# A change to a kernel

A Trainium2 kernel in raw Bass. Each change is traced through the code before it is run; then its result is given, and at the end why.

## The inputs

From the reference program:

~~~python
kernel_name = 'mk_gnn_resnorm_d1_gnn_r8_608c05'
~~~

The reference program's inputs, by name, type and shape:

~~~text
x: float32 [6250, 256]
src: int32 [200000]
dst: int32 [200000]
L0_gnn_W_gc: float32 [256, 256]
L0_gnn_b_gc: float32 [256]
L0_gnn_W_res: float32 [256, 256]
L0_gnn_b_res: float32 [256]
L0_gnn_Wg: float32 [256, 64]
L0_gnn_bg: float32 [64]
L0_gnn_w1: float32 [64, 256, 512]
L0_gnn_b1: float32 [64, 512]
L0_gnn_w2: float32 [64, 512, 256]
L0_gnn_b2: float32 [64, 256]
L0_gnn_gamma: float32 [256]
L0_gnn_beta: float32 [256]
~~~

## The kernel

This version passes the check below. Parts that the changes do not touch are left out, as marked.

~~~python
import concourse.bass as bass
from concourse import mybir
from contextlib import ExitStack
F32 = mybir.dt.float32
BF16 = mybir.dt.bfloat16
I32 = mybir.dt.int32
U32 = mybir.dt.uint32
I16 = mybir.dt.int16
ALU = mybir.AluOpType
ACT = mybir.ActivationFunctionType
AX = mybir.AxisListType
P = 128
N, D, EDGES = 6250, 256, 200000
H, EX, TOPK, CAP = 512, 64, 2, 1024
BN_EPS = LN_EPS = 1e-5
NT = -(-N // P)
LAST = N - (NT - 1) * P
NPAD = NT * P
EB = -(-EDGES // (P * P))
EFULL = EDGES // P
ETAIL = EDGES - EFULL * P
CPG = 8
COLS = EB * P
GCOLS = COLS // CPG
RING = 6
HOTS = 2
GROUPS = -(-EDGES // (P * CPG))
STEPS = -(-GROUPS // RING)
LASTQ = GROUPS - (STEPS - 1) * RING
HB = 16
HQ = 4
HSTEPS = -(-(-(-EDGES // P)) // (HQ * HB))
SLOTCH = CAP // P
SC = EX * SLOTCH
MAIN = 3
TG = 7
NB = NT // TG
PAD_SRC = NPAD - 1
PAD_DST = 50 * P
UNUSED = 1.0e6
POOL_SCALES = tuple(range(2, NB))
DVE_NORMS = 4
DK, HK = D // P, H // P
def graph_moe_kernel(nc, x, src, dst, W_gc, b_gc, W_res, b_res, Wg, bg, w1, b1, w2, b2, gamma, beta, out):
    ctx = ExitStack()
    with ctx:
        def sb(name, shape, dt=F32):
            return ctx.enter_context(nc.sbuf_tensor(name, shape, dt))
        def sem(name):
            return ctx.enter_context(nc.semaphore(name))
        table = nc.dram_tensor("table", (NPAD, D), F32, kind="Internal").ap()
        nodes = nc.dram_tensor("nodes", (NPAD, D), F32, kind="Internal").ap()
        y2 = nc.dram_tensor("y2", (TOPK * NPAD, D), F32, kind="Internal").ap()
# ... lines 54 to 65 left out
        wg = sb("wg", [P, DK, EX])
        bias = sb("bias", [P, D])
        bgb = sb("bgb", [P, EX])
        valid = sb("valid", [P, NT])
# ... lines 70 to 111 left out
        junk = sb("junk", [P, TOPK, EX], BF16)
        rk = sb("rk", [P, TOPK])
        rki = sb("rki", [P, 3, TOPK], I32)
        rkf = sb("rkf", [P, 2, TOPK])
        qs = sb("qs", [P, TOPK])
        inval = sb("inval", [P, NT])
        hnum = sb("hnum", [P, TOPK, NT])
        sel = sb("sel", [P, TOPK, SC], BF16)
        lo1 = sb("lo1", [P, TOPK, 2, P], BF16)
        top = sb("top", [P, NT, TOPK])
        rank = sb("rank", [P, NT, TOPK])
        gate = sb("gate", [P, NT, TOPK])
        tok_f = hot_low[:, :, :].rearrange("p j d -> p (j d)")[:, 0:SC]
        tok_t = hot_low[:, :, :].rearrange("p j d -> p (j d)")[:, SC:2 * SC]
        gidx, sidx = slots[:, 0, :], slots[:, 1, :]
        nch_f = sb("nch_f", [1, EX])
        nch_i = sb("nch_i", [1, EX], I32)
        b1r = sel[0:EX, :, :].rearrange("p k s -> p (k s)").bitcast(F32)
        b1T = sb("b1T", [P, HK, EX])
        b1e = sb("b1e", [P, HK])
        w1s = stage[:, 0:2 * DK * H].rearrange("p (b k h) -> p b k h", b=2, k=DK)
        w2s = stage[:, 2 * DK * H:4 * DK * H].rearrange("p (b j d) -> p b j d", b=2, j=HK)
        b2s = stage[:, 4 * DK * H:4 * DK * H + 2 * D].rearrange("p (b d) -> p b d", b=2)
        ybuf = stage[:, 0:4 * TG * D].rearrange("p (b k t d) -> p b k t d", b=2, k=TOPK, t=TG)
        sq = stage[:, 0:2 * TG * D].rearrange("p (b t d) -> p b t d", b=2, t=TG)
        arena = ring_low[:, :, :, :].rearrange("p a b c -> p (a b c)")
        taken_to = [0]
        def piece(n):
            taken_to[0] += n
            return arena[:, taken_to[0] - n:taken_to[0]]
        xg = piece(2 * MAIN * D).rearrange("p (b k d) -> p b k d", b=2, k=MAIN)
        xgT = piece(MAIN * D).rearrange("p (k c r) -> p k c r", k=MAIN, c=DK)
        h1 = piece(MAIN * H).rearrange("p (k j r) -> p k j r", k=MAIN, j=HK)
        outs = piece(2 * MAIN * D).rearrange("p (b k d) -> p b k d", b=2, k=MAIN)
        xgx = piece(D)
        xgTx = piece(D).rearrange("p (c r) -> p c r", c=DK)
        late = hot_low[:, :, :].rearrange("p a b -> p (a b)")
        gb = late[:, 0:2 * D].rearrange("p (a d) -> p a d", a=2)
        h1x = late[:, 2 * D:2 * D + H].rearrange("p (j r) -> p j r", j=HK)
        outx = mS
        mean, var, vroot, scale = xS, yS, tS[:, 0:DK, :].rearrange("p c r -> p (c r)"), tS[:, DK:2 * DK, :].rearrange("p c r -> p (c r)")
        slot_idx = sb("slot_idx", [P, 2, 2, MAIN], I32)
        xtra_idx = sb("xtra_idx", [P, 2], I32)
        stats = srcT[:, 0:TG * 6].rearrange("p (t s) -> p t s", s=6)
        mv = srcT[:, TG * 6:TG * 6 + 2 * NT].rearrange("p (t s) -> p t s", s=2)
        banks = [ctx.enter_context(nc.psum_tensor(f"bank{i}", [P, 512], F32)) for i in range(8)]
        lo_hot = stage[:, 0:HQ * HB * P // 2].bitcast(BF16).rearrange("p (b c n) -> p b c n", b=HQ, c=HB)
        hi0 = HQ * HB * P // 2
        hi_hot = stage[:, hi0:hi0 + HQ * HB * NT // 2].bitcast(BF16).rearrange("p (b c t) -> p b c t", b=HQ, c=HB)
        s0 = 2 * TG * D
        SFX = 656
        sfx = stage[0:1, s0:s0 + 2 * SFX].rearrange("o (a g) -> o a g", a=2)
        code_f = stage[0:1, s0 + 2 * SFX:s0 + 2 * SFX + GCOLS]
        sfx_one = code[:, :].bitcast(F32)
        scaled = stage[:, 0:2 * TG * D].rearrange("p (b t d) -> p b t d", b=2, t=TG)
        ini = sem("ini")
        const_p = sem("const_p")
        const_d = sem("const_d")
        src_loaded, dst_loaded, x_loaded, w_loaded = sem("src_loaded"), sem("dst_loaded"), sem("x_loaded"), sem("w_loaded")
        srch_f, dst_f = sem("srch_f"), sem("dst_f")
        tr_done, tr_copied = sem("tr_done"), sem("tr_copied")
        hi_diff, lo_ready, hi_ready, hist_mm = sem("hi_diff"), sem("lo_ready"), sem("hi_ready"), sem("hist_mm")
        mm_tr, mm_red, mm_row, nb_done = sem("mm_tr"), sem("mm_red"), sem("mm_row"), sem("nb_done")
        deg_ready, deg_sqrt, rs_ready = sem("deg_ready"), sem("deg_sqrt"), sem("rs_ready")
        h_ready = sem("h_ready")
        table_buf = [sem("table_buf0"), sem("table_buf1")]
        acc_zero = sem("acc_zero")
        code_ready = sem("code_ready")
        idx_ready = sem("idx_ready")
        gath = [sem(f"gath{q}") for q in range(RING)]
        hot_ready, group_mm, acc_added = sem("hot_ready"), sem("group_mm"), sem("acc_added")
        lo_rep, high_ones = sem("lo_rep"), sem("high_ones")
        hotx_ready, groupx_mm = sem("hotx_ready"), sem("groupx_mm")
        nd_recip, nd_root = sem("nd_recip"), sem("nd_root")
        nd_deg, nd_sqrt, nd_in, nd_tr, nd_t = sem("nd_deg"), sem("nd_sqrt"), sem("nd_in"), sem("nd_tr"), sem("nd_t")
        nd_proj, nd_y, nd_yst, nd_ytr, nd_yt, nd_logit = (sem("nd_proj"), sem("nd_y"), sem("nd_yst"), sem("nd_ytr"),
                                                          sem("nd_yt"), sem("nd_logit"))
        nd_pick, nd_rank, nd_sel, nd_slot = sem("nd_pick"), sem("nd_rank"), sem("nd_sel"), sem("nd_slot")
        y2_zeroed = sem("y2_zeroed")
        nd_stored = sem("nd_stored")
        slots_mm, tokens_clear, slots_ready = sem("slots_mm"), sem("tokens_clear"), sem("slots_ready")
        tables_done, gb_in, gap_ready, exp_ready = sem("tables_done"), sem("gb_in"), sem("gap_ready"), sem("exp_ready")
        b1_t = sem("b1_t")
        w1_in, w2_in, b2_in = ([sem(f"{w}_in{par}") for par in range(2)] for w in ("w1", "w2", "b2"))
        gathered = [[sem(f"gathered{par}{k}") for k in range(MAIN)] for par in range(2)]
        scattered = [[sem(f"scattered{par}{k}") for k in range(MAIN)] for par in range(2)]
        row_copied = sem("row_copied")
        slot_copied, tokens_t, tokens_s = sem("slot_copied"), sem("tokens_t"), sem("tokens_s")
        l1_done = [sem(f"l1_done{k}") for k in range(MAIN)]
        l2_done = [sem(f"l2_done{k}") for k in range(MAIN)]
        h1_ready, out_ready = sem("h1_ready"), sem("out_ready")
        xtra_copied, xtra_gathered, xtra_t, xtra_s = sem("xtra_copied"), sem("xtra_gathered"), sem("xtra_t"), sem("xtra_s")
        xtra_l1, xtra_h, xtra_l2, xtra_out, xtra_scattered = (sem("xtra_l1"), sem("xtra_h"), sem("xtra_l2"), sem("xtra_out"),
                                                              sem("xtra_scattered"))
        xtra_all, pool_starts = sem("xtra_all"), sem("pool_starts")
        y2_in = [sem("y2_in0"), sem("y2_in1")]
        combined, mean_mm, centered, squared, sq_used, var_mm = (sem("combined"), sem("mean_mm"), sem("centered"),
                                                                 sem("squared"), sem("sq_used"), sem("var_mm"))
        var_ready, var_sqrt, lnvar_ready, lnvar_sqrt = sem("var_ready"), sem("var_sqrt"), sem("lnvar_ready"), sem("lnvar_sqrt")
        scale_ready, pool_scaled, roots_ready, normed_d = sem("scale_ready"), sem("pool_scaled"), sem("roots_ready"), sem("normed_d")
        xbeta, normed, stored = sem("xbeta"), sem("normed"), sem("stored")
        def nth(e, par):
            return e // 2 if isinstance(e, int) else (e - par) // 2
        def landed(e, par):
            return nth(e, par) * 16 + 16
        def prior_scatter(e, par):
            return nth(e, par) * 16
        def out_bank(k):
            return banks[6 + k % 2][:, 0:D]
        def ring(q):
            return ring_low[:, q, :, :] if q < RING // 2 else ring_high[:, q - RING // 2, :, :]
        block = ctx.enter_context(nc.Block())
        T_BANKS = (4, 5, 6, 7)
        NTR = -(-EB // 4)
        LISTS = 3
        def group_code(eng, g):
            return eng.value_load(code[0:1, bass.ds(g, 1)], min_val=0, max_val=(1 << 24) - 1)
        def field(eng, c, k):
            return nc.s_assert_within(eng.snap((c >> (6 * k)) & 63), 0, NT if k > 1 else NT - 1,
                                      skip_runtime_bounds_check_because="the tables hold tiles below NT")
        def a_tile(t):
            return nc.s_assert_within(t, 0, NT - 1, skip_runtime_bounds_check_because="the codes hold tiles below NT")
        DEPTH = 3
        def ticks_of_group(eng, c, tick):
            before = field(eng, c, 2)
            now = field(eng, c, 3)
            with eng.If(now > before):
                i = a_tile(before)
                def behind(k, stage):
                    with eng.If(i > k - 1):
                        stage(nc.s_assert_within(i - k, 0, NT - 1 - k,
                                                 skip_runtime_bounds_check_because="the branch holds it above zero"))
                tick(i, behind)
        def last_ticks(eng, tick):
            i = field(eng, group_code(eng, GROUPS - 1), 3)
            with eng.If(i < NT):
                with eng.Fori(i, NT) as t:
                    t = a_tile(t)
                    def behind(k, stage):
                        with eng.If(t > k - 1):
                            stage(nc.s_assert_within(t - k, 0, NT - 1 - k,
                                                     skip_runtime_bounds_check_because="the branch holds it above zero"))
                    tick(t, behind)
            for t in range(NT, NT + DEPTH):
                def behind(k, stage):
                    if t - k < NT:
                        stage(t - k)
                tick(None, behind)
        def inv_sqrt(dve, r, s, d):
            dve.reciprocal(r, s)
            dve.drain()
            dve.tensor_tensor(s, r, r, ALU.mult)
            dve.drain()
            dve.tensor_tensor(s, s, d, ALU.mult)
            dve.drain()
            dve.tensor_scalar(s, s, -0.5, 1.5, ALU.mult, ALU.add)
            dve.drain()
            dve.tensor_tensor(r, r, s, ALU.mult)
        @block.sync
        def _(sp):
            sp.wait_ge(ini, 1)
            for raw, edges, loaded in ((raw_src, src, src_loaded), (raw_dst, dst, dst_loaded)):
                nb = EB - 1
                sp.dma_start(raw[:, 0:nb, :], edges[0:nb * P * P].rearrange("(b r e) -> r b e", r=P, e=P)).then_inc(loaded, 16)
                r = EFULL - nb * P
                sp.dma_start(raw[0:r, nb, :], edges[nb * P * P:EFULL * P].rearrange("(r e) -> r e", e=P)).then_inc(loaded, 16)
                sp.dma_start(raw[r:r + 1, nb, 0:ETAIL], edges[EFULL * P:EDGES].rearrange("(r e) -> r e", r=1)).then_inc(loaded, 16)
            sp.dma_start(xs[:, 0:NT - 1, :], x[0:(NT - 1) * P, :].rearrange("(t p) d -> p t d", p=P)).then_inc(x_loaded, 16)
            sp.dma_start(xs[0:LAST, NT - 1, :], x[(NT - 1) * P:N, :]).then_inc(x_loaded, 16)
            sp.dma_start(wgc[:, :, :], W_gc.rearrange("(k p) n -> p k n", p=P)).then_inc(w_loaded, 16)
            sp.dma_start(wres[:, :, :], W_res.rearrange("(k p) n -> p k n", p=P)).then_inc(w_loaded, 16)
            sp.dma_start(wg[:, :, :], Wg.rearrange("(k p) n -> p k n", p=P)).then_inc(w_loaded, 16)
            sp.dma_start(bias[:, :], b_gc.partition_broadcast(P)).then_inc(w_loaded, 16)
            sp.dma_start(yS[:, :], b_res.partition_broadcast(P)).then_inc(w_loaded, 16)
            sp.dma_start(bgb[:, :], bg.partition_broadcast(P)).then_inc(w_loaded, 16)
            sp.dma_start(b1r[:, :], b1).then_inc(w_loaded, 16)
            y2v = y2.rearrange("(p r) d -> p (r d)", p=P)
            with sp.Fori(0, TOPK * NPAD // P // 2) as i:
                sp.dma_start(y2v[:, bass.ds(i * (2 * D), 2 * D)], zeros[:, :]).then_inc(y2_zeroed, 16)
            sp.wait_ge(mm_red, 1)
            sp.dma_start(rng[0:1, 0, :], rng_f[:, 0, :]).then_inc(mm_row, 16)
# ... lines 293 to 297 left out
            def weights(e, par, first):
                if not first:
                    for k in range(MAIN):
                        sp.wait_ge(l1_done[k], e - 1)
                sp.dma_start(w1s[:, par, :, :], w1[bass.ds(e, 1), :, :].rearrange("o (k p) h -> p (o k) h", p=P)).then_inc(w1_in[par], 16)
                if not first:
                    for k in range(MAIN):
                        sp.wait_ge(l2_done[k], e - 1)
                    sp.wait_ge(out_ready, MAIN * e - MAIN)
                sp.dma_start(w2s[:, par, :, :], w2[bass.ds(e, 1), :, :].rearrange("o (j p) d -> p (o j) d", p=P)).then_inc(w2_in[par], 16)
                sp.dma_start(b2s[:, par, :], b2[bass.ds(e, 1), :].rearrange("o d -> (o d)").partition_broadcast(P)).then_inc(b2_in[par], 16)
# ... lines 309 to 321 left out
            for k in range(MAIN):
                sp.wait_ge(l2_done[k], EX)
            sp.wait_ge(out_ready, MAIN * EX)
            y2t = y2.rearrange("(k t p) d -> p k t d", k=TOPK, p=P)
            for g in range(NB):
# ... lines 327 to 330 left out
            for g in range(NB):
                sp.wait_ge(normed, g + 1)
                if g == NB - 1:
                    sp.wait_ge(normed_d, 1)
                full = TG if g < NB - 1 else TG - 1
                r = g * TG * P
                sp.dma_start(out[r:r + full * P, :].rearrange("(t p) d -> p t d", p=P), acc[:, g * TG:g * TG + full, 0:D]).then_inc(stored, 16)
# ... lines 338 to 340 left out
        def _(pool):
# ... lines 342 to 356 left out
            def hist(i, first):
                for q in range(HQ):
                    if not first:
                        pool.wait_ge(hist_mm, i * HQ + (q - HQ + 1))
                    pool.tensor_tensor(hi_hot[:, q, :, :],
                                       iota_f[:, 0:NT].unsqueeze(1).to_broadcast([P, HB, NT]),
                                       hiT[:, bass.ds((i * HQ + q) * HB, HB)].unsqueeze(2).to_broadcast([P, HB, NT]),
                                       ALU.subtract).then_inc(hi_diff, 1)
# ... lines 365 to 373 left out
            def start():
                pool.sem_inc(pool_starts, 1)
            for q in range(2):
                pool.wait_ge(table_buf[q], 16 * ((NB + 1 - q) // 2))
            def gather(it, first, final=False):
                for q in range(LASTQ if final else RING):
                    if first and q == RING // 2:
                        pool.wait_ge(code_ready, 1)
# ... lines 382 to 402 left out
            def load_slots(e, par, first):
                if not first:
                    pool.wait_ge(tokens_t, e - 1)
                    start()
                pool.tensor_copy(slot_idx[:, par, 0, :], gidx[:, bass.ds(e * SLOTCH, MAIN)]).then_inc(slot_copied, 1)
                pool.wait_ge(slot_copied, e + 1)
                start()
                for k in range(MAIN):
                    pool.indirect_dma_start(
                        out=xg[:, par, k, :], out_offset=None, in_=nodes[:, :],
                        in_offset=bass.IndirectOffsetOnAxis(ap=slot_idx[:, par, 0, k:k + 1], axis=0),
                        bounds_check=last_node, oob_is_err=False).then_inc(gathered[par][k], 16)
            def store_slots(e, par, first):
# ... lines 416 to 422 left out
                for k in range(MAIN):
                    pool.wait_ge(out_ready, e * MAIN + (k + 1))
                    start()
                    pool.indirect_dma_start(
# ... lines 427 to 430 left out
            pool.reg_mov(nextra, 0)
            def extra_chunks(e, nch):
                with pool.If(nch > MAIN):
                    with pool.Fori(MAIN, nch) as k:
                        col = nc.s_assert_within(e * SLOTCH + k, 0, SC - 1,
                                                 skip_runtime_bounds_check_because="no expert has more than SLOTCH chunks")
# ... lines 437 to 454 left out
            def chunks_of(e):
                return pool.value_load(nch_i[0:1, bass.ds(e, 1)], min_val=1, max_val=SLOTCH)
            def expert(e, par, first, ahead=True):
                extra_chunks(e, chunks_of(e))
                if ahead:
                    load_slots(e + 2, par, False)
                store_slots(e, par, first)
# ... lines 462 to 481 left out
        def _(act):
            n = 0
            for which in range(LISTS):
                target = (loT, hiT, dstT)[which]
                for c in range(NTR):
                    w = min(4, EB - 4 * c) * P
                    act.wait_ge(tr_done, n + 1)
                    act.activation(target[:, c * 512:c * 512 + w], banks[T_BANKS[n % 4]][:, 0:w], ACT.Copy).then_inc(tr_copied, 1)
                    n += 1
            def hist(i, first):
                for q in range(HQ):
                    if not first:
                        act.wait_ge(hist_mm, i * HQ + (q - HQ + 1))
                    act.activation(lo_hot[:, q, :, :],
                                   loT[:, bass.ds((i * HQ + q) * HB, HB)].unsqueeze(2).to_broadcast([P, HB, P]),
                                   ACT.Copy).then_inc(lo_rep, 1)
            act.wait_ge(srch_f, 2)
            hist(0, True)
            with act.Fori(1, HSTEPS) as i:
                hist(i, False)
            act.wait_ge(deg_ready, 1)
            act.activation(tmp[:, :], deg[:, :], ACT.Sqrt).then_inc(deg_sqrt, 1)
            act.sem_inc(nd_stored, 16)
            act.sem_inc(nd_yst, 1)
            act.wait_ge(b1_t, 1)
            act.activation(b1T[:, :, :], banks[3][:, 0:HK * EX], ACT.Copy)
            act.drain()
            act.wait_ge(code_ready, 1)
            def indices(it, q, first):
                if not first:
                    act.wait_ge(gath[q], it * (16 * CPG))
                act.activation(ring_idx[:, q, :], srcT[:, bass.ds((it * RING + q) * CPG, CPG)], ACT.Copy).then_inc(idx_ready, 1)
            def tick(i, behind):
                if i is not None:
                    act.wait_ge(nd_deg, i + 1)
                    act.activation(mS[:, :], acc[:, bass.ds(i, 1), 0:D], ACT.Copy)
                    act.activation(xS[:, :], xs[:, bass.ds(i, 1), :], ACT.Copy).then_inc(nd_in, 1)
                    act.activation(tmp[:, bass.ds(i, 1)], deg[:, bass.ds(i, 1)], ACT.Sqrt).then_inc(nd_sqrt, 1)
                def transposed_y(t):
                    act.wait_ge(nd_ytr, t + 1)
                    act.activation(ytS[:, :, :], banks[5][:, 0:D], ACT.Copy).then_inc(nd_yt, 1)
                behind(1, transposed_y)
                if i is not None:
                    act.wait_ge(nd_tr, i + 1)
                    act.activation(tS[:, :, :], banks[3][:, :], ACT.Copy).then_inc(nd_t, 1)
                def keep_y(t):
                    act.wait_ge(nd_y, t + 1)
                    act.dma_start(nodes[bass.ds(t * P, P), :], yS[:, :]).then_inc(nd_stored, 16)
                    act.activation(acc[:, bass.ds(t, 1), 0:D], yS[:, :], ACT.Copy).then_inc(nd_yst, 1)
                behind(1, keep_y)
                if i is not None:
                    r, d, s = rs[:, bass.ds(i, 1)], deg[:, bass.ds(i, 1)], tmp[:, bass.ds(i, 1)]
                    act.wait_ge(nd_recip, i + 1)
                    act.activation(s, r, ACT.Square)
                    act.drain()
                    act.activation(s, s, ACT.Identity, scale=d)
                    act.drain()
                    act.activation(s, s, ACT.Copy, scale=-0.5, bias=1.5)
                    act.drain()
                    act.activation(r, s, ACT.Identity, scale=r).then_inc(nd_root, 1)
            LEAD = RING
            for q in range(LEAD):
                indices(0, q, True)
            def step(it, first):
                for q in range(RING):
                    ahead = q + LEAD
                    indices(it + ahead // RING, ahead % RING, first and ahead < RING)
                    ticks_of_group(act, group_code(act, it * RING + q), tick)
            step(0, True)
            with act.Fori(1, STEPS - 1) as it:
                step(it, False)
            it = STEPS - 1
            for q in range(LASTQ):
                ticks_of_group(act, group_code(act, it * RING + q), tick)
            last_ticks(act, tick)
            act.wait_ge(gap_ready, 1)
            act.activation(gate[:, :, 1], gate[:, :, 1], ACT.Exp).then_inc(exp_ready, 1)
            nextra = act.alloc_register("act_nextra")
            act.reg_mov(nextra, 0)
            def expert(e, first):
                act.drain()
                act.activation(b1e[:, :], b1T[:, :, bass.ds(e, 1)], ACT.Copy)
                act.drain()
                nch = act.value_load(nch_i[0:1, bass.ds(e, 1)], min_val=1, max_val=SLOTCH)
                with act.If(nch > MAIN):
                    with act.Fori(MAIN, nch) as k:
                        act.reg_add(nextra, nextra, 1)
                        n = act.snap(nextra, min_val=1, max_val=EX * SLOTCH)
                        act.wait_ge(xtra_l1, n)
                        for j in range(HK):
                            last = act.activation(h1x[:, j, :], banks[5][:, j * P:(j + 1) * P], ACT.Gelu,
                                                  bias=b1e[:, j:j + 1])
                        last.then_inc(xtra_h, 1)
                for k in range(MAIN):
                    act.wait_ge(l1_done[k], e + 1)
                    if not first:
                        act.wait_ge(l2_done[k], e)
                    for j in range(HK):
                        last = act.activation(h1[:, k, j, :], banks[2 + k][:, j * P:(j + 1) * P], ACT.Gelu,
                                              bias=b1e[:, j:j + 1])
                    last.then_inc(h1_ready, 1)
            expert(0, True)
            with act.Fori(1, EX) as e:
                expert(e, False)
            for g in range(NB):
                act.wait_ge(centered, g + 1)
                if g >= 2:
                    act.wait_ge(sq_used, g - 1)
                act.activation(sq[:, g % 2, :, :], acc[:, g * TG:(g + 1) * TG, 0:D], ACT.Square).then_inc(squared, 1)
            act.wait_ge(var_ready, 1)
            act.activation(vroot[:, :], var[:, :], ACT.Sqrt).then_inc(var_sqrt, 1)
            def normalise(g):
                act.wait_ge(roots_ready, g + 1)
                for t in range(TG if g < NB - 1 else TG - DVE_NORMS):
                    tile = g * TG + t
                    last = act.activation(acc[:, tile, 0:D], acc[:, tile, 0:D], ACT.Identity, bias=deg[:, tile:tile + 1],
                                          scale=rs[:, tile:tile + 1])
                last.then_inc(normed, 1)
            for g in range(NB):
                act.wait_ge(lnvar_ready, g + 1)
                act.activation(tmp[:, g * TG:(g + 1) * TG], deg[:, g * TG:(g + 1) * TG], ACT.Sqrt).then_inc(lnvar_sqrt, 1)
                if g:
                    normalise(g - 1)
            normalise(NB - 1)
        @block.vector
        def _(dve):
            dve.memset(raw_src[:, EB - 1, :], PAD_SRC)
            dve.memset(raw_dst[:, EB - 1, :], PAD_DST)
            dve.memset(xs[:, NT - 1, :], 0.0)
            dve.memset(zeros[:, :], 0.0)
            dve.drain().then_inc(ini, 1)
            dve.memset(ones[:, :], 1.0)
            dve.memset(ones_b[:, :], 1.0)
            dve.memset(taken[:, :], 0.0)
            dve.memset(valid[:, :], 1.0)
            dve.wait_ge(const_p, 6)
            dve.tensor_scalar(ident[:, :], iota_f[:, :], pcol[:, 0:1], None, ALU.is_equal)
            dve.tensor_scalar(tri[:, :], iota_f[:, :], pcol[:, 0:1], None, ALU.is_gt)
            dve.drain()
            dve.tensor_scalar(valid[:, NT - 1:NT], pcol[:, :], float(LAST), None, ALU.is_lt)
            dve.drain()
            dve.tensor_scalar(inval[:, :], valid[:, :], -8192.0, 8192.0, ALU.mult, ALU.add)
            dve.tensor_scalar(ones_last[:, :], ones[:, :], valid[:, NT - 1:NT], None, ALU.mult)
            dve.drain().then_inc(const_d, 1)
            dve.wait_ge(src_loaded, 48)
            s_lo, s_hi = stage[:, 0:COLS].bitcast(I32), stage[:, COLS:2 * COLS].bitcast(I32)
            flat = raw_src[:, :, :].rearrange("p b e -> p (b e)")
            dve.tensor_scalar(s_lo, flat, P - 1, None, ALU.bitwise_and)
            dve.drain()
            dve.tensor_copy(stage[:, 2 * COLS:3 * COLS], s_lo).then_inc(srch_f, 1)
            dve.tensor_scalar(s_hi, flat, 7, None, ALU.arith_shift_right)
            dve.drain()
            dve.tensor_copy(stage[:, 3 * COLS:4 * COLS], s_hi).then_inc(srch_f, 1)
            dve.wait_ge(dst_loaded, 48)
            dstf = srcT[:, :]
            dve.tensor_copy(dstf, raw_dst[:, :, :].rearrange("p b e -> p (b e)")).then_inc(dst_f, 1)
            dve.drain()
            dv = dstf.rearrange("p (b e) -> p b e", e=P)
            dve.tensor_reduce(mnmx[:, 0, :], dv, op=ALU.min, axis=AX.X)
            dve.tensor_reduce(mnmx[:, 1, :], dv, op=ALU.max, axis=AX.X).then_inc(dst_f, 1)
            dve.wait_ge(tr_copied, 2 * NTR)
            def hist(i, first):
                for q in range(HQ):
                    dve.wait_ge(lo_rep, i * HQ + (q + 1))
                    dve.tensor_tensor(lo_hot[:, q, :, :], iota_b[:, :].unsqueeze(1).to_broadcast([P, HB, P]),
                                      lo_hot[:, q, :, :], ALU.is_equal).then_inc(lo_ready, 1)
                    dve.wait_ge(hi_diff, i * HQ + (q + 1))
                    dve.tensor_scalar(hi_hot[:, q, :, :], hi_hot[:, q, :, :], 0.0, None, ALU.is_equal).then_inc(hi_ready, 1)
            hist(0, True)
            with dve.Fori(1, HSTEPS) as i:
                hist(i, False)
            dve.wait_ge(tr_copied, LISTS * NTR)
            dve.scalar_tensor_tensor(srcT[:, :], hiT[:, :], float(P), loT[:, :], ALU.mult, ALU.add)
            dve.wait_ge(hist_mm, HQ * HSTEPS)
            dve.tensor_scalar(deg[:, :], banks[0][:, 0:NT], 1.0, None, ALU.max).then_inc(deg_ready, 1)
            dve.wait_ge(deg_sqrt, 1)
            inv_sqrt(dve, rs[:, :], tmp[:, :], deg[:, :])
            dve.drain().then_inc(rs_ready, 1)
            def scale_nodes(g):
                if g >= 2:
                    dve.wait_ge(table_buf[g % 2], 16 * (g // 2))
                for t in range(TG):
                    tile = g * TG + t
                    last = dve.tensor_scalar(scaled[:, g % 2, t, :], xs[:, tile, :], rs[:, tile:tile + 1], None, ALU.mult)
                last.then_inc(h_ready, 1)
            dve.wait_ge(x_loaded, 32)
            scale_nodes(0)
            scale_nodes(1)
            dve.wait_ge(mm_tr, 1)
            mt = banks[1][0:EB, 0:2 * P].rearrange("p (a g c) -> p a g c", a=2, c=CPG)
            dve.tensor_reduce(rng_f[:, 0, :], mt[:, 0, :, :], op=ALU.min, axis=AX.X)
            dve.tensor_reduce(rng_f[:, 1, :], mt[:, 1, :, :], op=ALU.max, axis=AX.X)
# ... lines 674 to 705 left out
            dve.wait_ge(w_loaded, 16 * 7)
            dve.tensor_tensor(bias[:, :], bias[:, :], yS[:, :], ALU.add)
            dve.drain()
            extra = dve.alloc_register("dve_extra")
            dve.reg_mov(extra, 0)
            def one_hots(it, q, first=False):
                g = it * RING + q
                if not (first and q < HOTS):
                    dve.wait_ge(group_mm, it * RING + (q - HOTS + 1))
                dve.tensor_scalar(dstq[:, q % HOTS, :], dstT[:, bass.ds(g * CPG, CPG)], neg_base[:, bass.ds(g, 1)], None, ALU.add)
                dve.drain()
                dve.tensor_tensor(hot[q % HOTS], iota_b[:, :].unsqueeze(1).to_broadcast([P, CPG, P]),
                                  dstq[:, q % HOTS, :].unsqueeze(2).to_broadcast([P, CPG, P]), ALU.is_equal).then_inc(hot_ready, 1)
            def extras(g, c):
                first_tile, last_tile = field(dve, c, 0), field(dve, c, 1)
                with dve.If(last_tile > first_tile):
                    with dve.Fori(first_tile + 1, last_tile + 1) as tile:
                        t = a_tile(tile)
# ... lines 724 to 735 left out
            def tick(i, behind):
# ... lines 737 to 739 left out
                def project(t):
                    r = rs[:, bass.ds(t, 1)]
                    dve.wait_ge(nd_root, t + 1)
                    dve.wait_ge(nd_proj, t + 1)
                    dve.wait_ge(nd_stored, t * 16 + 16)
                    dve.wait_ge(nd_yst, t + 1)
                    dve.tensor_tensor(yS[:, :], banks[4][:, D:2 * D], bias[:, :], ALU.add)
                    dve.drain()
                    dve.scalar_tensor_tensor(yS[:, :], banks[4][:, 0:D], r, yS[:, :], ALU.mult, ALU.add).then_inc(nd_y, 1)
# ... lines 749 to 799 left out
            one_hots(0, 0, True)
            dve.sem_inc(nd_pick, DEPTH)
            dve.sem_inc(nd_sel, DEPTH)
            def step(it, first, final=False):
                for q in range(LASTQ if final else RING):
                    g = it * RING + q
                    if q + 1 < (LASTQ if final else RING):
                        one_hots(it, q + 1, first)
                    elif not final:
# ... lines 809 to 856 left out
            def to_sbuf(e):
                dve.wait_ge(tokens_t, e + 1)
                dve.tensor_copy(xgT[:, 0:2, :, :], banks[0][:, :])
                dve.tensor_copy(xgT[:, 2, :, :], banks[1][:, 0:D]).then_inc(tokens_s, 1)
            nextra = dve.alloc_register("dve_nextra")
            dve.reg_mov(nextra, 0)
            def extra_chunks(e, par, nch):
                with dve.If(nch > MAIN):
                    with dve.Fori(MAIN, nch) as k:
                        dve.reg_add(nextra, nextra, 1)
                        n = dve.snap(nextra, min_val=1, max_val=EX * SLOTCH)
                        dve.wait_ge(xtra_t, n)
                        dve.tensor_copy(xgTx[:, :, :], banks[1][:, D:2 * D]).then_inc(xtra_s, 1)
                        dve.wait_ge(b2_in[par], landed(e, par))
                        dve.wait_ge(xtra_l2, n)
                        dve.tensor_tensor(outx[:, :], banks[6][:, 0:D], b2s[:, par, :], ALU.add).then_inc(xtra_out, 1)
            def expert(e, par, first, final=False):
                nch = dve.value_load(nch_i[0:1, bass.ds(e, 1)], min_val=1, max_val=SLOTCH)
                extra_chunks(e, par, nch)
                if not final:
                    to_sbuf(e + 1)
                dve.wait_ge(b2_in[par], landed(e, par))
                for k in range(MAIN):
                    dve.wait_ge(l2_done[k], e + 1)
                    if not first:
                        dve.wait_ge(scattered[par][k], prior_scatter(e, par))
                    dve.tensor_tensor(outs[:, par, k, :], out_bank(k), b2s[:, par, :], ALU.add).then_inc(out_ready, 1)
            to_sbuf(0)
            expert(0, 0, True)
# ... lines 886 to 916 left out
            def group_roots(g):
                v, root = deg[:, g * TG:(g + 1) * TG], rs[:, g * TG:(g + 1) * TG]
                dve.wait_ge(lnvar_sqrt, g + 1)
                inv_sqrt(dve, root, tmp[:, g * TG:(g + 1) * TG], v)
                dve.drain()
                dve.scalar_tensor_tensor(v, mv[:, g * TG:(g + 1) * TG, 0], -1.0, root, ALU.mult, ALU.mult).then_inc(roots_ready, 1)
            dve.wait_ge(xbeta, NB)
            for g in range(NB):
                yv = acc[:, g * TG:(g + 1) * TG, 0:D]
                if g in POOL_SCALES:
                    dve.wait_ge(pool_scaled, POOL_SCALES.index(g) + 1)
                else:
                    dve.tensor_tensor(yv, yv, scale[:, :].unsqueeze(1).to_broadcast([P, TG, D]), ALU.mult)
                    dve.drain()
# ... lines 931 to 949 left out
        def _(pe):
            pe.wait_ge(const_d, 1)
            n = 0
            for which in range(LISTS):
                if which < 2:
                    pe.wait_ge(srch_f, which + 1)
                    lists = stage[:, (2 + which) * COLS:(3 + which) * COLS]
                else:
                    pe.wait_ge(dst_f, 1)
                    lists = srcT[:, :]
# ... lines 960 to 971 left out
            def hist(i, first, final=False):
                for q in range(HQ):
                    pe.wait_ge(lo_ready, i * HQ + (q + 1))
                    pe.wait_ge(hi_ready, i * HQ + (q + 1))
                    for c in range(HB):
                        last = pe.matmul(banks[0][:, 0:NT], lo_hot[:, q, c, :], hi_hot[:, q, c, :],
                                         start=first and q == 0 and c == 0, stop=final and q == HQ - 1 and c == HB - 1,
                                         skip_group_check=True)
                    last.then_inc(hist_mm, 1)
# ... lines 981 to 989 left out
            def multiply(bank, hots, q, done):
                for j in range(CPG):
                    last = pe.matmul(bank[:, 0:D + 1], hots[:, j, :], ring(q)[:, j, :], start=j == 0, stop=j == CPG - 1)
                last.then_inc(done, 1)
            def tick(i, behind):
                if i is not None:
                    pe.wait_ge(nd_deg, i + 1)
                def places(t):
                    pe.wait_ge(nd_pick, t + (DEPTH + 1))
                    pe.matmul(banks[2][:, 5 * EX:6 * EX], tri[:, :], picked[:, :], start=True, stop=False)
                    pe.matmul(banks[2][:, 5 * EX:6 * EX], ones_b[:, :], taken[:, :], start=False, stop=True).then_inc(nd_rank, 1)
                behind(2, places)
                def slots(t):
                    pe.wait_ge(nd_sel, t + (DEPTH + 1))
                    for k in range(TOPK):
                        for a in range(2):
                            last = pe.matmul(banks[6 + a][:, :], lo1[:, k, a, :], sel[:, k, :], start=False, stop=False,
                                             skip_group_check=True)
                    last.then_inc(nd_slot, 1)
                behind(3, slots)
                if i is not None:
                    pe.wait_ge(nd_in, i + 1)
                    for k in range(2 * DK):
                        last = pe.transpose(banks[3][:, k * P:(k + 1) * P], (mS if k < DK else xS)[:, (k % DK) * P:(k % DK + 1) * P],
                                            ident[:, :])
                    last.then_inc(nd_tr, 1)
                def transpose_y(t):
                    pe.wait_ge(nd_y, t + 1)
                    for k in range(DK):
                        last = pe.transpose(banks[5][:, k * P:(k + 1) * P], yS[:, k * P:(k + 1) * P], ident[:, :])
                    last.then_inc(nd_ytr, 1)
# ... lines 1021 to 1028 left out
                def logits(t):
                    pe.wait_ge(nd_yt, t + 1)
                    for k in range(DK):
                        last = pe.matmul(banks[5][:, D:D + EX], ytS[:, k, :], wg[:, k, :], start=k == 0, stop=k == DK - 1)
                    last.then_inc(nd_logit, 1)
                behind(1, logits)
            pe.sem_inc(nd_rank, DEPTH)
            pe.sem_inc(nd_slot, DEPTH + 1)
            pe.wait_ge(w_loaded, 16 * 7)
            for j in range(HK):
                last = pe.transpose(banks[3][:, j * EX:(j + 1) * EX], b1r[:, j * P:(j + 1) * P], ident[0:EX, 0:EX])
            last.then_inc(b1_t, 1)
            zb = zeros[:, :].bitcast(BF16)
            pe.wait_ge(tr_copied, LISTS * NTR)
            for a in range(2):
                pe.matmul(banks[6 + a][:, :], zb[:, 0:P], zb[:, 0:SC], start=True, stop=False, skip_group_check=True)
            def step(it, first, final=False):
                for q in range(LASTQ if final else RING):
                    g = it * RING + q
                    c = group_code(pe, g)
                    first_tile, last_tile = field(pe, c, 0), field(pe, c, 1)
                    pe.wait_ge(gath[q], it * (16 * CPG) + 16 * CPG)
                    if first and q == RING // 2:
                        pe.wait_ge(high_ones, 1)
                    pe.wait_ge(hot_ready, g + 1)
                    if not (first and q < 2):
                        pe.wait_ge(acc_added, g - 1)
                    multiply(banks[q % 2], hot[q % HOTS], q, group_mm)
                    with pe.If(last_tile > first_tile):
                        with pe.Fori(first_tile + 1, last_tile + 1) as t:
                            pe.reg_add(extra, extra, 1)
                            n = pe.snap(extra, min_val=1, max_val=GROUPS * NT)
                            pe.wait_ge(hotx_ready, n)
                            multiply(banks[2], hotx, q, groupx_mm)
                    ticks_of_group(pe, c, tick)
            step(0, True)
            with pe.Fori(1, STEPS - 1) as it:
                step(it, False)
            step(STEPS - 1, False, True)
            last_ticks(pe, tick)
            for a in range(2):
                last = pe.matmul(banks[6 + a][:, :], zb[:, 0:P], zb[:, 0:SC], start=False, stop=True, skip_group_check=True)
            pe.matmul(banks[5][:, 2 * P:2 * P + EX], ones_b[:, :], taken[:, :], start=True, stop=True).then_inc(slots_mm, 1)
            nextra = pe.alloc_register("pe_nextra")
            pe.reg_mov(nextra, 0)
            def transpose_tokens(e, par):
                for k in range(MAIN):
                    pe.wait_ge(gathered[par][k], prior_scatter(e, par) + 16)
                    for c in range(DK):
                        last = pe.transpose(banks[k // 2][:, (k % 2) * D + c * P:(k % 2) * D + (c + 1) * P],
                                            xg[:, par, k, c * P:(c + 1) * P], ident[:, :])
                last.then_inc(tokens_t, 1)
            def first_layer(bank, par, xt, done):
                for j in range(HK):
                    for c in range(DK):
                        last = pe.matmul(bank[:, j * P:(j + 1) * P], w1s[:, par, c, j * P:(j + 1) * P], xt[:, c, :],
                                         start=c == 0, stop=c == DK - 1)
                last.then_inc(done, 1)
            def second_layer(dst, par, h, *done):
                for j in range(HK):
                    last = pe.matmul(dst, h[:, j, :], w2s[:, par, j, :], start=j == 0, stop=j == HK - 1)
                return last
            def expert(e, par, first, final=False):
                nch = pe.value_load(nch_i[0:1, bass.ds(e, 1)], min_val=1, max_val=SLOTCH)
                pe.wait_ge(w1_in[par], landed(e, par))
                pe.wait_ge(tokens_s, e + 1)
                with pe.If(nch > MAIN):
                    with pe.Fori(MAIN, nch) as k:
                        pe.reg_add(nextra, nextra, 1)
                        n = pe.snap(nextra, min_val=1, max_val=EX * SLOTCH)
                        pe.wait_ge(w2_in[par], landed(e, par))
                        if not first:
                            pe.wait_ge(out_ready, e * MAIN)
                        pe.wait_ge(xtra_gathered, n * 16)
                        for c in range(DK):
                            last = pe.transpose(banks[1][:, D + c * P:D + (c + 1) * P], xgx[:, c * P:(c + 1) * P], ident[:, :])
                        last.then_inc(xtra_t, 1)
                        pe.wait_ge(xtra_s, n)
                        first_layer(banks[5], par, xgTx, xtra_l1)
                        pe.wait_ge(xtra_h, n)
                        second_layer(banks[6][:, 0:D], par, h1x).then_inc(xtra_l2, 1)
                        pe.wait_ge(xtra_out, n)
                        pe.transpose(banks[5][:, 0:P], ident[:, :], ident[:, :])
                for k in range(MAIN):
                    if k == 0:
                        first_layer(banks[2 + k], par, xgT[:, k, :, :], l1_done[k])
                    else:
                        with pe.If(nch > k):
                            first_layer(banks[2 + k], par, xgT[:, k, :, :], l1_done[k])
                        with pe.Else():
                            pe.sem_inc(l1_done[k], 1)
                if not final:
                    transpose_tokens(e + 1, 1 - par)
                pe.wait_ge(w2_in[par], landed(e, par))
                if not first:
                    pe.wait_ge(out_ready, e * MAIN)
                for k in range(MAIN):
                    pe.wait_ge(h1_ready, e * MAIN + (k + 1))
                    if k == 0:
                        second_layer(out_bank(k), par, h1[:, k, :, :]).then_inc(l2_done[k], 1)
                    else:
                        with pe.If(nch > k):
                            if k == 2:
                                pe.wait_ge(out_ready, e * MAIN + 1)
                            second_layer(out_bank(k), par, h1[:, k, :, :]).then_inc(l2_done[k], 1)
                        with pe.Else():
                            pe.sem_inc(l2_done[k], 1)
            transpose_tokens(0, 0)
            pe.wait_ge(tables_done, 1)
            expert(0, 0, True)
            expert(1, 1, False)
            with pe.Fori(1, EX // 2 - 1) as i:
                expert(i * 2, 0, False)
                expert(i * 2 + 1, 1, False)
            expert(EX - 2, 0, False)
            expert(EX - 1, 1, False, True)
            for g in range(NB):
                pe.wait_ge(combined, g + 1)
                for t in range(TG):
                    tile = g * TG + t
                    last = pe.matmul(banks[0][:, 0:D], (ones_last if tile == NT - 1 else ones)[:, :], acc[:, tile, 0:D],
                                     start=tile == 0, stop=tile == NT - 1)
            last.then_inc(mean_mm, 1)
            for g in range(NB):
                pe.wait_ge(squared, g + 1)
                for t in range(TG):
                    tile = g * TG + t
                    last = pe.matmul(banks[1][:, 0:D], (ones_last if tile == NT - 1 else ones)[:, :], sq[:, g % 2, t, :],
                                     start=tile == 0, stop=tile == NT - 1)
                last.then_inc(sq_used, 1)
            pe.drain().then_inc(var_mm, 1)
_INS = ['x', 'src', 'dst', 'L0_gnn_W_gc', 'L0_gnn_b_gc', 'L0_gnn_W_res', 'L0_gnn_b_res', 'L0_gnn_Wg', 'L0_gnn_bg',
        'L0_gnn_w1', 'L0_gnn_b1', 'L0_gnn_w2', 'L0_gnn_b2', 'L0_gnn_gamma', 'L0_gnn_beta']
_OUTS = [((6250, 256), 'float32')]
def kernel(**inputs):
    import numpy as _np
    import concourse.bacc as _bacc
    from concourse import mybir as _mybir
    from concourse.bass_utils import run_bass_kernel_spmd as _run
    nc = _bacc.Bacc("TRN2", target_bir_lowering=False, num_devices=1)
    arrays, args = {}, []
    for name in _INS:
        a = _np.ascontiguousarray(inputs[name])
        arrays[f"in_{name}_dram"] = a
        args.append(nc.dram_tensor(f"in_{name}_dram", a.shape, _mybir.dt.from_np(a.dtype), kind="ExternalInput").ap())
    for i, (shape, dtype) in enumerate(_OUTS):
        dt = _mybir.dt.from_np(_np.dtype(dtype))
        args.append(nc.dram_tensor(f"out_{i}_dram", shape, dt, kind="ExternalOutput").ap())
    graph_moe_kernel(nc, *args)
    r = _run(nc, [arrays], core_ids=[0])
    return r.results[0]["out_0_dram"]
~~~

## The check

Each version is built for the chip and then run in the instruction-level simulator with its race detector on. The run must end, and the outputs must be finite and agree with the reference within bounds. A version can fail by a data race, a semaphore race, a deadlock, NaN or inf, wrong values, a read of memory that it has not written, or a refusal by the build. The simulator fills memory that was never written with NaN and refuses most reads of bytes that still belong to an earlier tile.

## Change 1, to the kernel above

~~~diff
--- before.py
+++ after.py
@@ -572,7 +572,7 @@
                             last = act.activation(h1x[:, j, :], banks[5][:, j * P:(j + 1) * P], ACT.Gelu,
                                                   bias=b1e[:, j:j + 1])
                         last.then_inc(xtra_h, 1)
-                for k in range(MAIN):
+                def hidden(k):
                     act.wait_ge(l1_done[k], e + 1)
                     if not first:
                         act.wait_ge(l2_done[k], e)
@@ -580,6 +580,12 @@
                         last = act.activation(h1[:, k, j, :], banks[2 + k][:, j * P:(j + 1) * P], ACT.Gelu,
                                               bias=b1e[:, j:j + 1])
                     last.then_inc(h1_ready, 1)
+                hidden(0)
+                for k in range(1, MAIN):
+                    with act.If(nch > k):
+                        hidden(k)
+                    with act.Else():
+                        act.sem_inc(h1_ready, 1)
             expert(0, True)
             with act.Fori(1, EX) as e:
                 expert(e, False)
@@ -1123,11 +1129,12 @@
                 if not first:
                     pe.wait_ge(out_ready, e * MAIN)
                 for k in range(MAIN):
-                    pe.wait_ge(h1_ready, e * MAIN + (k + 1))
                     if k == 0:
+                        pe.wait_ge(h1_ready, e * MAIN + 1)
                         second_layer(out_bank(k), par, h1[:, k, :, :]).then_inc(l2_done[k], 1)
                     else:
                         with pe.If(nch > k):
+                            pe.wait_ge(h1_ready, e * MAIN + (k + 1))
                             if k == 2:
                                 pe.wait_ge(out_ready, e * MAIN + 1)
                             second_layer(out_bank(k), par, h1[:, k, :, :]).then_inc(l2_done[k], 1)
~~~

### Trace

1. Hunk by hunk.
   - Hunk 1 (ACT): the loop `for k in range(MAIN):` becomes a function `hidden(k)`.
   - Hunk 2 (ACT): `hidden(0)` always runs. For k = 1, 2, `hidden(k)` runs under `act.If(nch > k)`, and otherwise `act.sem_inc(h1_ready, 1)` runs. Touched: `h1[:, k]`, banks 3 and 4, `l1_done[k]`, `l2_done[k]`, `h1_ready`, register `nch`.
   - Hunk 3 (PE): `pe.wait_ge(h1_ready, e * MAIN + (k + 1))` moves into the taken branches. For k = 0 it is `e * MAIN + 1`. Touched: `h1_ready`, banks 6 and 7.

2. Totals. Does `h1_ready` still rise by 3 per expert? Each k gives exactly one increment, from the last activation or from `sem_inc`. After expert 0 it is 3, after expert 30 it is 93, after expert 63 it is 192. PE waits for 1, 2, 3 in expert 0, for 91, 92, 93 in expert 30, and for 190, 191, 192 in expert 63. The counts agree, so no wait lacks increments.

3. Do both engines take the same branch? ACT uses `nch = act.value_load(nch_i[0:1, bass.ds(e, 1)], ...)` and PE loads the same word. Both compare it with k. The name `nch` is loaded before `hidden` on ACT. The branches agree.

4. Waits dropped with the skipped block on ACT: `l1_done[k] >= e + 1` and `l2_done[k] >= e`. A skipped k neither reads bank 2+k nor writes `h1[:, k]`, so it needs neither. When k is used later at expert e', `hidden(k)` waits `l1_done[k] >= e' + 1` and `l2_done[k] >= e'`. PE increments both once per expert on either branch, so those thresholds stay right. Can a later `pe.sem_inc(l1_done[k], 1)` overtake an earlier matmul's increment? In the earlier expert that matmul had `nch > k`, so PE waited on `h1_ready` for that k afterwards. That argument is only as good as `h1_ready`.

5. Is each `h1_ready` threshold met by one definite increment? Take expert 0 with `nch` = 2, about the mean: 12500 assignments over 64 experts is about 195 tokens, which fills two chunks of 128. ACT issues `hidden(0)`, four Gelu activations with `last.then_inc(h1_ready, 1)`, then waits `l1_done[1] >= 1`, issues four more for k = 1, then reaches `act.sem_inc(h1_ready, 1)` for k = 2.

6. What orders that `sem_inc` after the Gelus? The Trainium skill's PSUM page says semaphore ops are sequencer instructions, and that the sequencer waits only for earlier instructions to be dispatched, not to complete. It demands a drain for a standalone completion signal. No `act.drain()` stands between `last.then_inc(h1_ready, 1)` and the `sem_inc`. The test `nch > k` uses a register already loaded, so it depends on no activation. The ACT queue is 8 deep, so all eight Gelus can be queued when the `sem_inc` executes.

7. Consequence with numbers: the activation of k = 0 brings `h1_ready` to 1, and the `sem_inc` can bring it to 2 while the k = 1 Gelus still write `h1[:, 1]`. PE at `pe.wait_ge(h1_ready, e * MAIN + (k + 1))`, k = 1, e = 0, needs 2 and may go. `second_layer(out_bank(1), par, h1[:, 1, :, :])` then reads `h1` before ACT has finished it. The threshold 2 can be met by two different increments.

8. With `nch` = 1 it is shorter: two `sem_inc` follow `hidden(0)` directly, and PE's wait for `e * MAIN + 1` can be met by the first of them, before any Gelu of `hidden(0)` ends.

9. Does anything else hold PE? Between the first layers and the `h1_ready` wait stand `transpose_tokens(e + 1, 1 - par)`, `w2_in` and `out_ready >= e * MAIN`. None concerns this expert's Gelus. `xtra_h` belongs to `nch > MAIN`, where no `sem_inc` runs.

10. Does the slip cross experts? `expert` on ACT opens with `act.drain()`, so expert e's increments land before those of e+1. The ambiguity lies within one expert.

11. Contrast with PE: its own skips use `pe.sem_inc(l1_done[k], 1)` and `pe.sem_inc(l2_done[k], 1)` on semaphores kept per k, so a skip of k = 2 cannot count for k = 1. `h1_ready` is one semaphore for all k, so that protection is absent there.

12. Weighing. Counts and branches agree, so no deadlock is expected. The fault is `h1_ready` being raised both by completing activations and by unordered `sem_inc` of the same expert, reachable whenever some expert has fewer than three chunks. The unordered read of `h1` is its result, and wrong values would depend on timing. The forecast is a semaphore race, with the data race on `h1` as the nearest alternative.

Verdict before the run: it fails with a semaphore race (chance of passing: 9 in 100).

### Result

The version failed with a semaphore race.

~~~text
SemaphoreRace: Activation (I-2727) increments semaphore 196:h1_ready from 2 to 3 and is not ordered after PE (I-9595)'s wait for it >= 1, which can be met by Activation (I-2708) (incremented it to 1) and also by this update: on hardware the wait may pass after either.
~~~

## Trying a fix

Steps 6 to 8 found it. In expert 0, I-2708 is the last Gelu of `hidden(0)`, I-2727 the k = 2 `act.sem_inc(h1_ready, 1)` raising 2 to 3, and I-9595 PE's k = 0 wait for 1. The skip's increment must follow the Gelus' completion.

~~~diff
--- before.py
+++ after.py
@@ -586,5 +586,5 @@
                         hidden(k)
                     with act.Else():
-                        act.sem_inc(h1_ready, 1)
+                        act.drain().then_inc(h1_ready, 1)
             expert(0, True)
             with act.Fori(1, EX) as e:
~~~

The drain ends after all earlier Gelus, so each skip's increment follows every increment that PE's waits of this expert count. Totals stay at 3 per expert. PE's own skips look safe: `l1_done[k]` is ordered through the `h1_ready` wait in the taken branch, `l2_done[k]` through `out_ready`. What remains is a hidden order that came from the dropped waits, perhaps in left-out lines; a pass is likely. Chance of passing: 84 in 100.

The patched version passed the check.

The run confirms that ordering each skip's increment behind the Gelus removes the race; the patched version was not run on a chip. The patch cures the fault and keeps every skip. No Gelu of the same expert stands behind a skip's drain, since a skipped k = 1 means a skipped k = 2, and the next `expert` opens with `act.drain()` anyway. PE's own `sem_inc` skips needed no mending. The forecast's doubt about left-out lines was a guess; this run brought out no fault there.

## Why change 1 failed

The deciding rule is on the Trainium skill's PSUM page: sequencer semaphore operations wait only for earlier engine instructions to be dispatched, not to complete.

In the kernel before the change every `h1_ready` increment came from an activation, so the increments landed in the order of the work they stood for. A chip would be harmed too: PE could read `h1` before the Gelus finish (not run).

The trace in hindsight. The forecast before the first run was right. Step 6 decided it, by setting the undrained `sem_inc` against activations still in flight; step 11 found that `h1_ready` is shared over all k. Step 7 followed threshold 2 for `nch` = 2, and step 8 gave threshold 1 only for `nch` = 1. Step 5's 195 tokens is the true mean, 12500 over 64 experts, but two chunks for expert 0 is an assumption about the routing. Step 4's claim that a skipped k needs neither wait agrees with the patched version, which leaves both inside the branch and passed; step 4 tied its argument to a sound `h1_ready`, which the drain supplies.

To carry over. When a skipped branch replaces an engine instruction's increment with a bare `sem_inc`, check whether that semaphore also counts engine work still in flight; if it does, the bare increment can meet the wait meant for that work.
